# A change to a kernel

A Trainium2 kernel in raw Bass. Each change is traced through the code before it is run; then its result is given, and at the end why.

## The inputs

The reference program's inputs, by name, type and shape:

~~~text
x: float32 [128, 64, 128]
ctx_1024: float32 [128, 64, 128]
mask_1x1xSxS2_ik0: int32 [1, 1, 64, 64]
L0_attn_W_in: float32 [128, 512]
L0_attn_conv_w: float32 [4, 1, 256]
L0_attn_conv_b: float32 [256]
L0_attn_W_x: float32 [256, 96]
L0_attn_W_dt: float32 [64, 256]
L0_attn_b_dt: float32 [256]
L0_attn_A_log: float32 [256, 16]
L0_attn_D: float32 [256]
L0_attn_W_out: float32 [256, 128]
L0_xattn_Wq: float32 [128, 128]
L0_xattn_bq: float32 [128]
L0_xattn_Wk: float32 [128, 128]
L0_xattn_bk: float32 [128]
L0_xattn_Wv: float32 [128, 128]
L0_xattn_bv: float32 [128]
L0_xattn_Wo: float32 [128, 128]
L0_xattn_bo: float32 [128]
L0_ffn_weight: float32 [128, 128]
L0_ffn_aux_weight1: float32 [128, 128]
L0_ffn_aux_weight2: float32 [128, 128]
L0_ffn_bias: float32 [128]
~~~

## The kernel

This version passes the check below. Parts that the changes do not touch are left out, as marked.

~~~python
import numpy as np
import concourse.bass as bass
from concourse import mybir
from contextlib import ExitStack
def decoder_layer(nc, t, out_dram):
    F32, BF16, I32 = mybir.dt.float32, mybir.dt.bfloat16, mybir.dt.int32
    ALU, ACT, AX = mybir.AluOpType, mybir.ActivationFunctionType, mybir.AxisListType
    B, S, D = t["x"].shape
    P = 128
    NB = 8
    R = NB * S
    G = B // NB
    NP = R // P
    CH = t["L0_attn_W_out"].shape[0]
    NH2 = CH // P
    NS = t["L0_attn_A_log"].shape[1]
    KC = t["L0_attn_conv_w"].shape[0]
    DTR = t["L0_attn_W_dt"].shape[0]
    SSP = DTR + 2 * NS
    H = 16
    HD = D // H
    HP = H // 2
    NU = 2 * NP
    SP_ = KC - 1 + S
    VW = HD + 1
# ... lines 26 to 28 left out
    N4, C32 = 4, 32
    NQ = NS // N4
    NG = CH // C32
    STEPS = NQ * NG // 2
    HALF = STEPS // NH2
# ... lines 34 to 75 stand in the diff
        return (k * (STEPS // 2) + n // 2) % NST * 2 + n % 2
# ... lines 77 to 87 stand in the diff
        bank = bank_of(name, k)
        return before(k, bank) + [j[0] for j in jobs(k, bank)].index(name) + 1
    def read_before(name, bank, k):
        order = [j[0] for j in jobs(k)]
        return before(k, bank) + sum(j[1] == bank for j in jobs(k)[:order.index(name)])
    def added(eng, k, pair):
        if pair == 7:
            eng.wait_ge(work_ready, ready("y1", k + 1))
        elif pair == 3:
            eng.wait_ge(work_ready, ready("y0", k))
        else:
            eng.wait_ge(y_added, k * 6 + (pair if pair > 3 else pair + 1))
    def wait(eng, semaphore, value):
        if value > 0:
            eng.wait_ge(semaphore, value)
    ctx = ExitStack()
    with ctx:
        def sb(name, shape, dt=F32):
            return ctx.enter_context(nc.sbuf_tensor(name, shape, dt))
        def sem(name):
# ... lines 108 to 114 stand in the diff
        brows = sb("brows", [SSP, R], BF16)
        mhalf = sb("mhalf", [P, 2, NP])
        maski = sb("maski", [P, S], I32)
        maskneg = sb("maskneg", [P, S], BF16)
        w_in = sb("w_in", [P, 2 * CH])
        w_conv = sb("w_conv", [P, KC, CH])
        w_x = sb("w_x", [P, NH2, SSP])
# ... lines 122 to 136 left out
        kT = sb("kT", [P, NB, S])
        k_bd = sb("k_bd", [P, NB, HP, S])
        v_bd = sb("v_bd", [P, NB, HP, 2 * VW])
        th = sb("th", [P, NH2, R])
        h = sb("h", [P, 2, NH2, R])
        sg = sb("sg", [P, NH2, R])
        ssp = sb("ssp", [SSP + 1, 2, R])
        dt = sb("dt", [P, NH2, R])
        u = sb("u", [P, NH2, R])
# ... lines 146 to 152 stand in the diff
        yg = sb("yg", [P, NH2, R])
        x_res = sb("x_res", [P, NP, D])
        stats = sb("stats", [P, 3, NP, 6])
        mv = sb("mv", [P, 3, NP, 2])
        rstd = sb("rstd", [P, 4, 3, NP])
        eps = sb("eps", [P, 2, NP])
        zero = sb("zero", [P, 2, NP])
# ... lines 160 to 162 left out
        qT = sb("qT", [P, R])
        nmax = sb("nmax", [P, 2, H])
        pr = sb("pr", [P, 2, 2, R])
# ... lines 166 to 174 left out
        ps = ctx.enter_context(nc.psum_tensor("ps", [P, 8, 512], F32))
        da = ps[:, DA_BANK:DA_BANK + 2, :]
        bc_rows = nc.dram_tensor("bc_rows", [2, 2 * NS, R], F32, kind="Internal").ap()
        dt_rows = nc.dram_tensor("dt_rows", [2, NH2, P, R], F32, kind="Internal").ap()
        u_rows = nc.dram_tensor("u_rows", [2, NH2, P, R], F32, kind="Internal").ap()
        taps_in, bias_in, ssp_in, consts_in = sem("taps_in"), sem("bias_in"), sem("ssp_in"), sem("consts_in")
        x_loaded, ctx_loaded, xres_loaded = sem("x_loaded"), sem("ctx_loaded"), sem("xres_loaded")
        kbd_loaded = sem("kbd_loaded")
# ... lines 183 to 189 stand in the diff
        stored = sem("stored")
# ... lines 191 to 204 stand in the diff
        max_ready = sem("max_ready")
        scanned = sem("scanned")
        cs_ready = sem("cs_ready")
        ln_stats = [sem(f"ln{i}_stats") for i in range(3)]
        u_ready = sem("u_ready")
        dbu_ready = sem("dbu_ready")
        cs_pool = sem("cs_pool")
        ln_pow = [sem(f"ln{i}_pow") for i in range(3)]
        rstd_ready = [sem(f"ln{i}_rstd") for i in range(3)]
        r3_ready = sem("r3_ready")
# ... lines 215 to 222 left out
        def _(sp):
# ... lines 224 to 244 left out
            with nc.allow_non_contiguous_dma(reason="channels of small vectors go to the partitions"):
                for dst, src in for_taps:
                    sp.dma_start(dst, src).then_inc(taps_in, 16)
                sp.dma_start(x_in[:, :, :], x_rows[0]).then_inc(x_loaded, 16)
                sp.dma_start(brow[:, 0:CH], row(t["L0_attn_conv_b"], SSP)).then_inc(bias_in, 16)
                for dst, src in for_ssp:
                    sp.dma_start(dst, src).then_inc(ssp_in, 16)
                for dst, src in loads:
                    sp.dma_start(dst, src).then_inc(consts_in, 16)
            sp.dma_start(ctx_in[:, :, :], ctx_rows[0]).then_inc(ctx_loaded, 16)
            def spread_states(dst, first, group, loaded):
                for i in range(N4):
                    sp.dma_start(dst[i * C32:(i + 1) * C32, :],
                                 bc_rows[group % 2, first + i:first + i + 1, :].to_broadcast([C32, R])
                                 ).then_inc(loaded, 16)
            def spread_channels(dst, rows, group, half, loaded, blocks=slice(0, N4)):
                src = rows[group % 2, half].rearrange("(j c) r -> c j r", c=C32)[:, blocks, :]
# ... lines 262 to 273 stand in the diff
                                 kT[hh * HD:(hh + 1) * HD, :, :]).then_inc(kbd_loaded, 16)
            for k in range(-2, G + 3):
                kk = kinds(k)
                nxt = (k + 1) % 2
                if "S" in kk:
# ... lines 279 to 292 stand in the diff
                        load_keys(first)
                if "S" in kk:
                    wait(sp, exp_ready, k * STEPS * 2)
                    sp.wait_ge(dt_stored[1], (k + 1) * 16)
# ... lines 297 to 302 stand in the diff
                if "A" in kk:
                    sp.wait_ge(bank_read[bank_of("ssp", k)], read("ssp", k))
                    sp.dma_start(bc_rows[nxt], ssp[DTR:SSP, nxt, :]).then_inc(bc_stored, 16)
                if "V" in kk and k < G:
                    sp.wait_ge(o_ready, k - 2)
                    sp.dma_start(out_rows[k - 3], o[:, :, :]).then_inc(stored, 16)
                if k == -1:
                    sp.wait_ge(bank_read[bank_of("dt0", k)], read("dt0", k))
# ... lines 311 to 316 left out
                    spread_channels(dt_rep, dt_rows, 0, 0, dt_begun, slice(0, 2))
                    sp.wait_ge(u_stored[0], 16)
                    spread_channels(u_rep, u_rows, 0, 0, u_begun, slice(0, 2))
                    spread_channels(dt_rep, dt_rows, 0, 0, dt_loaded[0], slice(2, N4))
# ... lines 321 to 326 stand in the diff
                    sp.dma_start(u_rows[nxt, 1], u[:, 1, :]).then_inc(u_stored[1], 16)
                elif "A" in kk:
                    for c in range(NH2):
                        sp.wait_ge(bank_read[bank_of(f"dt{c}", k)], read(f"dt{c}", k))
# ... lines 331 to 333 left out
                    wait(sp, exp_ready, (k * STEPS + HALF) * 2)
                    sp.wait_ge(dt_stored[0], (k + 2) * 16)
                    spread_channels(dt_rep, dt_rows, k + 1, 0, dt_loaded[0])
                    wait(sp, dbu_ready, k * STEPS + HALF + 2)
                    sp.wait_ge(bc_stored, (k + 2) * 16)
                    spread_states(b_rep[:, 0, :], 0, k + 1, b_loaded[0])
                    sp.wait_ge(u_stored[0], (k + 2) * 16)
                    spread_channels(u_rep, u_rows, k + 1, 0, u_loaded[0])
                    sp.wait_ge(u_ready, (k + 1) * NH2 + 2)
                    sp.dma_start(u_rows[nxt, 1], u[:, 1, :]).then_inc(u_stored[1], 16)
# ... lines 344 to 349 stand in the diff
                if "V" in kk and k >= G:
                    sp.wait_ge(o_ready, k - 2)
                    sp.dma_start(out_rows[k - 3], o[:, :, :]).then_inc(stored, 16)
            sp.wait_ge(stored, (G + 1) * 16)
        @block.tensor
        def _(pe):
            mm = nc.tensor.matmul
            pe.wait_ge(pool_const, POOL_IDENT)
            def attention_weights():
                pe.wait_ge(consts_in, N_CONSTS * 16)
                pe.wait_ge(bank_read[bank_of("dt0", -1)], read("dt0", -1))
                pe.wait_ge(bank_read[bank_of("dt1", -1)], read("dt1", -1))
                for i in range(6):
                    last = nc.tensor.transpose(ps[:, 4 + i // 4, (i % 4) * P:(i % 4 + 1) * P], wraw[:, i, :], ident[:, :])
                last.then_inc(pe_const, 1)
# ... lines 365 to 367 left out
                mm(ps[:, 6, 0:D], fT[:, 1, :], wraw[:, 6, :], start=True, stop=True).then_inc(pe_const, 1)
                pe.wait_ge(act_const, 7)
                mm(ps[:, 7, 0:D], fT[:, 0, :], f_aux, start=True, stop=True).then_inc(pe_const, 1)
                pe.wait_ge(act_const, ACT_CONSTS)
                pe.wait_ge(dve_const, DVE_CONSTS)
            def iteration(k, par):
                kk = kinds(k)
                nxt = 1 - par
                def job(name):
                    wait(pe, bank_read[bank_of(name, k)], read(name, k) - 1)
                    return ps[:, bank_of(name, k), :]
                def wait_read(name):
                    pe.wait_ge(bank_read[bank_of(name, k)], read(name, k))
                def transposes(bank, src):
                    for i in range(NP):
                        last = nc.tensor.transpose(bank[:, i * P:(i + 1) * P], src[:, i, :], ident[:, :])
                    last.then_inc(work_ready, 1)
                def rows_times(bank, lhsT, weights, bias, residual=None):
                    mm(bank, ones_b[:, 0:P], brows[:, bias:bias + D].unsqueeze(1).to_broadcast([SSP, NP, D]),
                       start=True, stop=False, skip_group_check=True)
                    if residual is not None:
                        rows_of(bank, residual)
                    for i in range(NP):
                        last = mm(bank[:, i * D:(i + 1) * D], lhsT[:, i * P:(i + 1) * P], weights,
                                  start=False, stop=True, skip_group_check=True)
                    last.then_inc(work_ready, 1)
# ... lines 394 to 406 stand in the diff
                        mm(banks[c], identb[:, :], maskneg[:, :].unsqueeze(1).to_broadcast([P, H // 2, S]),
                           start=True, stop=False, skip_group_check=True)
                    for b in range(2):
                        for c in range(2):
# ... lines 411 to 420 stand in the diff
                    last.then_inc(work_ready, 1)
                def weigh_values(i):
                    bank = job(f"pv{i}")
                    wait_read(f"pt{2 * i}")
                    wait_read(f"pt{2 * i + 1}")
                    for c in range(HP):
                        src = prT[:, (2 * i + c // 4) % 3, :]
                        for b in range(2):
                            last = mm(bank[b * S:(b + 1) * S, c * 2 * VW:(c + 1) * 2 * VW],
                                      src[:, (c % 4) * P + b * S:(c % 4) * P + (b + 1) * S],
                                      v_bd[:, 2 * i + b, c, :], start=True, stop=True, skip_group_check=True)
                    last.then_inc(work_ready, 1)
                def base_y(half):
                    wait(pe, bank_read[Y_BANK], read("y0", k) if half == 1 else before(k, Y_BANK) + (1 if "T" in kk else 0))
                    mm(ps[:, Y_BANK, :], skip[:, half, :], h[:, par, half, :], start=True, stop=False,
                       skip_group_check=True)
                def add_y(pair, group):
                    for n in (2 * pair, 2 * pair + 1):
                        half, q, first = step_of(n)
                        for c in range(2):
                            j = first % 4 + c
                            last = mm(ps[j * C32:(j + 1) * C32, Y_BANK, :], ysel[:, :],
# ... lines 443 to 445 left out
                def piece(name):
                    first = name[-1] == "-"
                    name = name.strip("-")
                    kind, c = (name[:-1], int(name[-1])) if name[-1].isdigit() else (name, 0)
# ... lines 450 to 470 left out
                    if kind == "ssp":
# ... lines 472 to 477 left out
                        for c in range(NH2):
                            last = mm(bank[0:SSP, :], w_x[:, c, :], h[:, nxt, c, :], start=c == 0, stop=c == NH2 - 1)
# ... lines 480 to 491 left out
                    if kind == "v":
                        bank = job(name)
                        for b in range(NB):
                            for e in range(2):
                                last = mm(bank[e * S:(e + 1) * S, b * HP * HD:(b + 1) * HP * HD],
# ... lines 497 to 499 left out
                        last.then_inc(work_ready, 1)
                    if kind == "outp":
# ... lines 502 to 504 left out
                        wait_read("y1")
                        for i in range(NP):
                            for c in range(NH2):
                                last = mm(bank[:, i * D:(i + 1) * D], yg[:, c, i * P:(i + 1) * P], w_out[:, c, :],
                                          start=False, stop=c == NH2 - 1, skip_group_check=True)
                        last.then_inc(work_ready, 1)
                    if kind == "x1tr":
                        bank = job(name)
                        wait_read("outp")
                        transposes(bank, x1[:, nxt, :, :])
                    if kind == "qT":
# ... lines 516 to 523 stand in the diff
                        weigh_values(c)
                    if kind == "atr":
                        bank = job(name)
                        wait_read("pv3")
                        transposes(bank, att)
                    if kind == "wo":
                        bank = job(name)
                        wait_read("atr")
                        rows_times(bank, attT, wT[:, 3, :], CH, x1[:, par, :, :])
                    if kind == "x2tr":
                        bank = job(name)
                        wait_read("wo")
                        transposes(bank, x2)
                    if kind == "ffn":
                        bank = job(name)
# ... lines 539 to 551 stand in the diff
                        else:
# ... lines 553 to 567 stand in the diff
                        if kind in kk:
                            piece(name)
                    if k == -1 and n == 8:
                        attention_weights()
# ... lines 572 to 575 left out
        def _(act):
            A = nc.scalar.activation
            nc.scalar.preload_act_table_set("exp_and_others")
            act.wait_ge(pool_const, POOL_XTP)
            def attention_weights():
                act.wait_ge(consts_in, N_CONSTS * 16)
                for i in range(N4):
                    rows = slice(i * C32, (i + 1) * C32)
                    A(a_rep[rows, :, :], a_all[rows, :, :].rearrange("p g (q i) -> p g q i", i=N4)[:, :, :, i],
                      ACT.Exp).then_inc(act_const, 1)
                act.wait_ge(pe_const, 1)
                A(wT[:, :, :], ps[:, 4, :].rearrange("p (i d) -> p i d", i=4), ACT.Copy).then_inc(act_const, 1)
                A(fT, ps[:, 5, 0:2 * D].rearrange("p (i d) -> p i d", i=2), ACT.Copy).then_inc(act_const, 1)
                act.wait_ge(pe_const, 2)
                A(f_aux, ps[:, 6, 0:D], ACT.Copy).then_inc(act_const, 1)
# ... lines 591 to 598 left out
            def iteration(k, par):
                kk = kinds(k)
                nxt = 1 - par
                def work(name):
                    act.wait_ge(work_ready, ready(name, k))
# ... lines 604 to 606 left out
                def copy(name, dst, func=ACT.Copy, **kw):
                    src = work(name)
                    if len(dst.shape) == 3:
                        src = src.rearrange("p (i d) -> p i d", i=dst.shape[1])
                    A(dst, src, func, **kw).then_inc(bank_read[bank_of(name, k)], 1)
                def exp_da(n):
                    half, q, first = step_of(n)
                    if k == 0 and n == 0:
                        act.wait_ge(dt_begun, N4 * 16)
                    elif n % HALF == 0 or k == 0 and n == 1:
                        act.wait_ge(dt_loaded[half], (k + 1) * N4 * 16)
                    for c in range(2):
# ... lines 619 to 624 stand in the diff
                    elif group < G - 3:
                        act.wait_ge(rstd_ready[1], group + 2)
                    else:
                        act.wait_ge(rstd_ready[2], group - (G - 3) + 1)
                    for i in range(NP):
                        last = A(dst[:, i, :], src[:, i, :], ACT.Identity, bias=rstd[:, 3, w, i:i + 1],
# ... lines 631 to 639 stand in the diff
                            pair = (j - 3) // 2
                            act.wait_ge(work_ready, ready(f"pv{pair}", k - 1 if i == 3 else k))
                        copy(f"pt{j}", prT[:, j % 3, :])
                def tanh_conv0(it):
                    act.wait_ge(work_ready, ready("conv0", it))
                    A(th[:, 0, :], ps[:, bank_of("conv0", it), :], ACT.Tanh).then_inc(th_ready[0], 1)
# ... lines 646 to 650 left out
                def step_sizes():
                    wait(act, u_ready, (k + 1) * NH2)
                    for c in range(NH2):
                        wait(act, dt_stored[c], (k + 1) * 16)
                        A(dt[:, c, :], work(f"dt{c}"), ACT.Softplus).then_inc(bank_read[bank_of(f"dt{c}", k)], 1)
                def pieces_a(m):
                    if m == 3:
                        A(th[:, 1, :], work("conv1"), ACT.Tanh).then_inc(th_ready[1], 1)
                    if m == 5:
                        act.wait_ge(work_ready, ready("ssp", k))
                        A(ssp[0:SSP, nxt, :], ps[0:SSP, bank_of("ssp", k), :],
                          ACT.Copy).then_inc(bank_read[bank_of("ssp", k)], 1)
# ... lines 663 to 673 left out
                def copy_values():
                    v_new = work("v")
                    for e in range(2):
                        half = slice(e * S, (e + 1) * S)
                        last = A(v_bd[half, :, :, e * VW:e * VW + HD],
# ... lines 679 to 748 left out
                if k == 0:
                    act.wait_ge(dve_const, DVE_CONSTS)
                for m in range(STEPS):
                    if k == -1 and m == 11:
# ... lines 753 to 758 stand in the diff
                        pieces_s(m)
                    if "U" in kk:
                        pieces_u(m)
                    if "V" in kk and m == 10:
# ... lines 763 to 773 left out
        def _(dve):
            V = nc.vector
            count = {"steps": 0, "consts": 0}
            def const(ins):
                count["consts"] += 1
                ins.then_inc(dve_const, 1)
# ... lines 780 to 799 left out
            const(V.memset(w_dt[DTR:SSP, :], 0.0))
            dve.wait_ge(taps_in, N_TAPS * 16)
            for tap in range(KC):
                const(V.scalar_tensor_tensor(w_conv[:, tap, :], w_conv[:, tap, :], 0.5, w_in[:, 0:CH], ALU.mult, ALU.mult))
            assert count["consts"] == DVE_TAPS
            dve.wait_ge(bias_in, 16)
# ... lines 806 to 812 stand in the diff
            settle()
# ... lines 814 to 821 stand in the diff
            def attention_weights():
                dve.wait_ge(consts_in, N_CONSTS * 16)
                V.tensor_copy(bv_cols, bv[:, 0:1].to_broadcast([P, P])).then_inc(bv_ready, 1)
                const(V.tensor_scalar(maskneg[:, :], maski[:, :], 0, NEG, ALU.is_equal, ALU.mult))
                for c in range(NH2):
                    const(V.tensor_scalar(skip[:, c, :], ident[:, :], d_skip[:, c:c + 1], None, ALU.mult))
                dve.wait_ge(act_const, N4)
# ... lines 829 to 835 left out
            def iteration(k, par):
# ... lines 837 to 842 left out
                def work(name):
                    dve.wait_ge(work_ready, ready(name, k))
# ... lines 845 to 847 left out
                def statistics(w, src):
                    for i in range(NP):
                        last = V.bn_stats(stats[:, w, i, :], src[:, i, :])
                    step(last)
                    V.memset(unused[:, :], 0.0)
                    for i in range(NP):
                        last = V.bn_aggr(mv[:, w, i, :], stats[:, w, i, :])
                    last.then_inc(ln_stats[w], 1)
# ... lines 856 to 877 stand in the diff
                    bank = bank_of(f"pv{i}", weighed)
                    heads = ps[:, bank, 0:H * VW].rearrange("p (h d) -> p h d", d=VW)
                    step(V.reciprocal(rden[:, i % 2, :], heads[:, :, HD]))
                    V.tensor_tensor(att[:, i, :].rearrange("p (h d) -> p h d", d=HD), heads[:, :, 0:HD],
                                    rden[:, i % 2, :].unsqueeze(2).to_broadcast([P, H, HD]),
                                    ALU.mult).then_inc(bank_read[bank], 1)
                def scan(n):
                    if n % 2 == 0 and k * STEPS + n >= 2 * NST:
                        pair = n // 2 - NST
                        added(dve, k if pair >= 0 else k - 1, pair % (STEPS // 2))
                    for c in range(2):
                        dve.wait_ge(exp_ready, (k * STEPS + n) * 2 + c + 1)
                        if c == 0:
                            dve.wait_ge(dbu_ready, k * STEPS + n + 1)
                        V.tensor_tensor_scan(st[:, states(k, n), c * R:(c + 1) * R], da[:, c, :],
# ... lines 893 to 899 stand in the diff
                                    ALU.mult).then_inc(cs_ready, 1)
                def gate_y(half):
                    gated = k if half == 0 else k - 1
                    dve.wait_ge(bank_read[bank_of(f"gate{half}", gated)], read(f"gate{half}", gated))
                    V.tensor_tensor(yg[:, half, :], work(f"y{half}"), sg[:, half, :],
                                    ALU.mult).then_inc(bank_read[Y_BANK], 1)
                def first_norm():
                    statistics(0, rows(work("outp")))
                def second_norm():
                    statistics(1, rows(work("wo")))
                def third_norm(group):
                    dve.wait_ge(r3_ready, group + 1)
                    statistics(2, f)
                def end_t():
                    third_norm(k - 3)
# ... lines 915 to 930 stand in the diff
                    divide(2, step, k)
                    divide(3, step, k)
                    second_norm()
                    third_norm(k - 2)
                def silu_conv0(it):
                    dve.wait_ge(th_ready[0], it + 3)
                    dve.wait_ge(work_ready, ready("conv0", it))
                    V.scalar_tensor_tensor(h[:, it % 2, 0, :], th[:, 0, :], 1.0, ps[:, bank_of("conv0", it), :], ALU.add,
                                           ALU.mult).then_inc(bank_read[bank_of("conv0", it)], 1)
# ... lines 940 to 966 left out
                    if n == 8:
                        gate_y(0)
                def second_t(n):
                    if n == 0:
# ... lines 971 to 981 stand in the diff
                    end_t()
                    return
                if k > G:
                    if "U" in kk:
# ... lines 986 to 1016 left out
        def _(pool):
# ... lines 1018 to 1029 left out
            def iteration(k, par):
# ... lines 1031 to 1052 left out
                def third_norm(group):
                    pool.wait_ge(ln_stats[2], group + 1)
                    inverse_deviation(2, group - (G - 3))
                def dbu_of(n, group):
                    half, q, first = step_of(n)
                    if group == 0 and n == 0:
                        pool.wait_ge(u_begun, N4 * 16)
                    elif n % HALF == 0 or group == 0 and n == 1:
                        pool.wait_ge(u_loaded[half], (group + 1) * N4 * 16)
                    if half == 0 and n % 2 == 0:
                        pool.wait_ge(b_loaded[q], (group + 1) * N4 * 16)
                    wait(pool, scanned, (group * STEPS + n + 1 - NDB) * 2)
                    Q.tensor_tensor(dbu[:, (group * STEPS + n) % NDB, :].rearrange("p (c r) -> p c r", c=2), u_rep[:, first:first + 2, :],
                                    b_rep[:, q, :].unsqueeze(1).to_broadcast([P, 2, R]), ALU.mult).then_inc(dbu_ready, 1)
# ... lines 1067 to 1078 stand in the diff
                    Q.tensor_tensor(u[:, c, :], dt[:, c, :], h[:, group % 2, c, :], ALU.mult).then_inc(u_ready, 1)
                def add_ffn():
                    pool.wait_ge(bank_read[bank_of("ffn", k)], read("ffn", k))
                    wait(pool, o_ready, k - 2)
                    Q.tensor_tensor(f[:, :, :], x2[:, :, :], f[:, :, :], ALU.add).then_inc(r3_ready, 1)
                if k >= G:
# ... lines 1085 to 1093 left out
                for n in range(STEPS):
# ... lines 1095 to 1106 left out
                    if "U" in kk and n == 13:
                        add_ffn()
                    if "A" in kk and n == 15:
                        dbu_of(0, k + 1)
            over_groups(pool, iteration)
# ... lines 1112 to 1118 stand in the diff
        "L0_ffn_weight", "L0_ffn_aux_weight1", "L0_ffn_aux_weight2", "L0_ffn_bias"]
def kernel(**inputs):
    import numpy as _np
    import concourse.bacc as _bacc
    from concourse import mybir as _mybir
# ... lines 1124 to 1134 left out
~~~

## The check

Each version is built for the chip and then run in the instruction-level simulator with its race detector on. The run must end, and the outputs must be finite and agree with the reference within bounds. A version can fail by a data race, a semaphore race, a deadlock, NaN or inf, wrong values, a read of memory that it has not written, or a refusal by the build. The simulator fills memory that was never written with NaN and refuses most reads of bytes that still belong to an earlier tile.

## Change 1, to the kernel above

~~~diff
--- before.py
+++ after.py
@@ -34,42 +34,42 @@
     def step_of(n):
         half, q, pair = n // HALF, n % HALF // 2, n % 2
         return half, q, half * (NG // NH2) + 2 * pair
-    POOL_PAIRS = (0, 2, 4, 6)
-    C_PLACES = sorted({pair % NQ for pair in POOL_PAIRS})
+    POOL_C = (0, 1, 4, 5, 8, 9, 12, 13)
     def by_pool(n):
-        return n // 2 in POOL_PAIRS
+        return n in POOL_C
     def products(n, pool):
         return sum(by_pool(i) == pool for i in range(n))
     POOL_STEPS = products(STEPS, True)
     DVE_STEPS = STEPS - POOL_STEPS
+    C_PAIRS = [p for p in range(STEPS // 2) if not (by_pool(2 * p) and by_pool(2 * p + 1))]
     assert R == 512 and NH2 == 2 and NP == 4 and SSP == 96 and NS == 16 and STEPS == 16 and G % 2 == 0
     DA_BANK, C_BANK, Y_BANK = 0, 2, 3
     NST = 3
     NDB = 3
     PIECES = [
-        [("y1", 3, "T"), ("conv1-", 4, "A")],
+        [("sc6", 5, "U"), ("y1", 3, "T"), ("conv1-", 4, "A")],
         [("outp", 7, "T"), ("pt6", 5, "U"), ("pt7", 6, "U")],
         [("conv1", 4, "A")],
         [("pv3", 6, "U"), ("gate0", 5, "S"), ("x1tr", 7, "T")],
         [("ssp", 4, "A"), ("atr", 7, "U"), ("gate1", 6, "S")],
         [("wo", 7, "U"), ("qT", 5, "T"), ("dt0", 4, "A")],
-        [("sc0", 5, "T"), ("dt1", 7, "A")],
-        [("v", 4, "T")],
+        [("sc0-", 5, "T"), ("dt1", 7, "A")],
+        [("v", 4, "T"), ("sc0", 5, "T")],
         [("y0", 3, "S"), ("pt0", 5, "T"), ("pt1", 6, "T"), ("x2tr", 7, "U")],
-        [("ctr", 4, "S"), ("sc2", 5, "T")],
-        [("pv0", 4, "T"), ("ffn", 7, "U")],
+        [("ctr", 4, "S"), ("sc2-", 5, "T")],
+        [("pv0", 4, "T"), ("ffn", 7, "U"), ("sc2", 5, "T")],
         [("pt2", 5, "T"), ("pt3", 6, "T")],
-        [("xtr", 7, "B"), ("kT", 4, "S"), ("sc4", 5, "T")],
-        [("pv1", 4, "T"), ("conv0-", 7, "B")],
+        [("xtr", 7, "B"), ("kT", 4, "S"), ("sc4-", 5, "T")],
+        [("pv1", 4, "T"), ("sc4", 5, "T"), ("conv0-", 7, "B")],
         [("pt4", 5, "T"), ("pt5", 6, "T"), ("conv0", 7, "B")],
-        [("sc6", 5, "T"), ("pv2", 4, "T")]]
+        [("sc6-", 5, "T"), ("pv2", 4, "T")]]
     TAIL = [
-        [("y1", 3, "T"), ("outp", 7, "T"), ("pt6", 0, "U"), ("pt7", 1, "U"), ("pv3", 4, "U"), ("v", 2, "T"),
-         ("x1tr", 3, "T"), ("atr", 0, "U"), ("qT", 7, "T"), ("wo", 4, "U"), ("sc0", 5, "T"), ("sc2", 0, "T"),
-         ("sc4", 2, "T"), ("pt0", 7, "T"), ("pt1", 4, "T"), ("sc6", 5, "T"), ("x2tr", 4, "U"), ("pv0", 7, "T"),
-         ("pt2", 0, "T"), ("pt3", 1, "T"), ("ffn", 4, "U"), ("pv1", 7, "T"), ("pt4", 2, "T"), ("pt5", 3, "T"),
+        [("y1", 3, "T"), ("sc6", 5, "U"), ("outp", 7, "T"), ("pt6", 0, "U"), ("pt7", 1, "U"), ("pv3", 4, "U"), ("v", 2, "T"),
+         ("x1tr", 3, "T"), ("atr", 0, "U"), ("qT", 7, "T"), ("wo", 4, "U"), ("sc0-", 5, "T"), ("sc2-", 0, "T"), ("sc0", 5, "T"),
+         ("sc4-", 2, "T"), ("sc2", 0, "T"), ("pt0", 7, "T"), ("pt1", 4, "T"), ("sc6-", 5, "T"), ("sc4", 2, "T"), ("x2tr", 4, "U"),
+         ("pv0", 7, "T"), ("pt2", 0, "T"), ("pt3", 1, "T"), ("ffn", 4, "U"), ("pv1", 7, "T"), ("pt4", 2, "T"), ("pt5", 3, "T"),
          ("pv2", 7, "T")],
-        [("pt6", 0, "U"), ("pt7", 1, "U"), ("pv3", 4, "U"), ("atr", 2, "U"), ("wo", 7, "U"), ("x2tr", 3, "U"),
+        [("sc6", 5, "U"), ("pt6", 0, "U"), ("pt7", 1, "U"), ("pv3", 4, "U"), ("atr", 2, "U"), ("wo", 7, "U"), ("x2tr", 3, "U"),
          ("ffn", 5, "U")]]
     JOBS = [piece for slot in PIECES for piece in slot if piece[0][-1] != "-"]
     def states(k, n):
@@ -77,11 +77,13 @@
     def kinds(k):
         return "".join(c for c, first in (("B", -2), ("A", -1), ("S", 0), ("T", 1), ("U", 2), ("V", 3)) if first <= k < first + G)
     def jobs(k, bank=None):
-        return [j for j in (JOBS if k < G else TAIL[k - G] if k < G + 2 else []) if j[2] in kinds(k) and bank in (None, j[1])]
+        return [j for j in (JOBS if k < G else TAIL[k - G] if k < G + 2 else []) if j[0][-1] != "-" and j[2] in kinds(k) and bank in (None, j[1])]
     def before(k, bank=None):
         return sum(len(jobs(i, bank)) for i in range(-2, k))
     def bank_of(name, k):
         return next(j[1] for j in jobs(k) if j[0] == name)
+    def scored_in(i, it):
+        return it + 1 if i == 3 else it
     def ready(name, k):
         return before(k) + [j[0] for j in jobs(k)].index(name) + 1
     def read(name, k):
@@ -108,7 +110,6 @@
             return ctx.enter_context(nc.semaphore(name))
         ident = sb("ident", [P, P])
         identb = sb("identb", [P, P], BF16)
-        selc = sb("selc", [SSP, NQ, P])
         ysel = sb("ysel", [P, C32])
         ones_b = sb("ones_b", [SSP, R], BF16)
         bpart = sb("bpart", [SSP, R], BF16)
@@ -146,7 +147,7 @@
         dt_rep = sb("dt_rep", [P, NG, R])
         u_rep = sb("u_rep", [P, NG, R])
         b_rep = sb("b_rep", [P, NQ, R])
-        c_rep = sb("c_rep", [P, len(C_PLACES), R])
+        c_rep = sb("c_rep", [P, NQ, R])
         dbu = sb("dbu", [P, NDB, 2 * R])
         st = sb("st", [P, 2 * NST, 2 * R])
         brow, brest = st[0:SSP, 2 * NST - 1, 0:R], st[0:SSP, 2 * NST - 1, R:2 * R]
@@ -183,7 +184,7 @@
         bc_stored, dt_stored, u_stored = (sem("bc_stored"), [sem(f"dt_half{i}_stored") for i in range(NH2)],
                                            [sem(f"u_half{i}_stored") for i in range(NH2)])
         b_loaded = [sem(f"b{q}_loaded") for q in range(NQ)]
-        c_loaded = [sem(f"c{i}_loaded") for i in C_PLACES]
+        c_loaded = [sem(f"c{i}_loaded") for i in range(NQ)]
         dt_loaded = [sem(f"dt_half{i}_loaded") for i in range(NH2)]
         u_loaded = [sem(f"u_half{i}_loaded") for i in range(NH2)]
         dt_begun, u_begun = sem("dt_begun"), sem("u_begun")
@@ -191,14 +192,14 @@
         pool_const, act_const, dve_const, pe_const = (sem("pool_const"), sem("act_const"), sem("dve_const"),
                                                       sem("pe_const"))
         work_ready = sem("work_ready")
-        c_ready = sem("c_ready")
+        scored = sem("scored")
         y_added = sem("y_added")
         bank_read = {bank: sem(f"bank{bank}_read") for bank in range(8)}
         th_ready = [sem(f"th{c}_ready") for c in range(NH2)]
         tg_ready = sem("tg_ready")
         exp_ready = sem("exp_ready")
+        c_ready = sem("c_ready")
         f_ready = sem("f_ready")
-        pr_ready = sem("pr_ready")
         o_ready = sem("o_ready")
         dve_step = sem("dve_step")
         bv_ready = sem("bv_ready")
@@ -262,12 +263,11 @@
                 for i in range(N4):
                     sp.dma_start(dst[i * C32:(i + 1) * C32, half * N4 + blocks.start:half * N4 + blocks.stop, :],
                                  src).then_inc(loaded, 16)
-            def load_c(place, group):
-                q = C_PLACES[place]
-                last = max(pair for pair in POOL_PAIRS if pair % NQ == q)
+            def load_c(q, group):
                 if group > 0:
-                    sp.wait_ge(cs_pool, (group - 1) * POOL_STEPS + products(2 * last + 2, True))
-                spread_states(c_rep[:, place, :], NS + N4 * q, group, c_loaded[place])
+                    wait(sp, cs_pool, (group - 1) * POOL_STEPS + products(2 * (q + NQ) + 2, True))
+                    wait(sp, c_ready, (group - 1) * len(C_PAIRS) + sum(p <= q + NQ for p in C_PAIRS))
+                spread_states(c_rep[:, q, :], NS + N4 * q, group, c_loaded[q])
             def load_keys(first):
                 for hh in range(first, first + 4):
                     sp.dma_start(k_bd[hh * HD:(hh + 1) * HD, :, hh % HP, :],
@@ -279,14 +279,14 @@
                     wait(sp, dbu_ready, k * STEPS)
                     for q in (2, 3):
                         spread_states(b_rep[:, q, :], N4 * q, k, b_loaded[q])
-                    load_c(1, k)
+                    load_c(2, k)
                 if "A" in kk and k + 2 < G:
                     sp.wait_ge(bank_read[bank_of("xtr", k - 1)], read("xtr", k - 1))
                     sp.dma_start(x_in[:, :, :], x_rows[k + 2]).then_inc(x_loaded, 16)
                 if "T" in kk:
                     sp.wait_ge(bank_read[bank_of("kT", k - 1)], read("kT", k - 1))
                     if "U" in kk:
-                        sp.wait_ge(work_ready, ready("sc6", k - 1))
+                        sp.wait_ge(scored, (k - 1) * NP)
                     else:
                         sp.wait_ge(pool_const, POOL_CONSTS)
                     for first in range(0, H, 4):
@@ -297,6 +297,7 @@
                     spread_channels(dt_rep, dt_rows, k, 1, dt_loaded[1])
                     sp.wait_ge(u_stored[1], (k + 1) * 16)
                     spread_channels(u_rep, u_rows, k, 1, u_loaded[1])
+                    load_c(3, k)
                     if "T" in kk:
                         sp.wait_ge(bank_read[bank_of("outp", k)], read("outp", k))
                     sp.dma_start(x_res[:, :, :], x_rows[k]).then_inc(xres_loaded, 16)
@@ -321,6 +322,7 @@
                     spread_channels(u_rep, u_rows, 0, 0, u_loaded[0], slice(2, N4))
                     spread_states(b_rep[:, 1, :], N4, 0, b_loaded[1])
                     load_c(0, 0)
+                    load_c(1, 0)
                     sp.wait_ge(bank_read[bank_of("dt1", k)], read("dt1", k))
                     sp.dma_start(dt_rows[nxt, 1], dt[:, 1, :]).then_inc(dt_stored[1], 16)
                     sp.wait_ge(u_ready, 2)
@@ -344,6 +346,7 @@
                     wait(sp, dbu_ready, k * STEPS + HALF + 4)
                     spread_states(b_rep[:, 1, :], N4, k + 1, b_loaded[1])
                     load_c(0, k + 1)
+                    load_c(1, k + 1)
                 if "S" in kk and k + 1 < G:
                     sp.wait_ge(bank_read[bank_of("ctr", k)], read("ctr", k))
                     sp.dma_start(ctx_in[:, :, :], ctx_rows[k + 1]).then_inc(ctx_loaded, 16)
@@ -394,13 +397,13 @@
                 def rows_of(bank, src, first=False):
                     mm(bank, ident[:, :], src.rearrange("p i d -> p (i d)"), start=first, stop=False,
                        skip_group_check=True)
-                def scores(j):
-                    i = j // 2
-                    job(f"sc{j}")
-                    wait(pe, bank_read[bank_of(f"sc{j}", k) + 1], read_before(f"sc{j}", bank_of(f"sc{j}", k) + 1, k))
-                    first = bank_of(f"sc{j}", k)
+                def scores(i):
+                    name, it = f"sc{2 * i}", scored_in(i, k)
+                    first = bank_of(name, it)
+                    wait(pe, bank_read[first], read(name, it) - 1)
+                    wait(pe, bank_read[first + 1], before(it, first + 1) if it > k else read_before(name, first + 1, k))
                     banks = [ps[:, first, :], ps[:, first + 1, :]]
-                    if j == 0:
+                    if i == 0:
                         wait_read("qT")
                         pe.wait_ge(kbd_loaded, k * H * 16)
                     for c in range(2):
@@ -411,10 +414,18 @@
                             half = slice(c * HP * HD, (c + 1) * HP * HD)
                             last = mm(banks[c][b * S:(b + 1) * S, :], qT[half, (2 * i + b) * S:(2 * i + b + 1) * S],
                                       k_bd[half, 2 * i + b, :, :], start=False, stop=True, skip_group_check=True)
+                    last.then_inc(scored, 1)
+                def less_maxima(i):
+                    first = bank_of(f"sc{2 * i}", k)
+                    pe.wait_ge(max_ready, (k - (2 if i == 3 else 1)) * NP + i + 1)
+                    for c in range(2):
+                        last = mm(ps[:, first + c, :], ident[:, :],
+                                  nmax[:, i % 2, c * HP:(c + 1) * HP].unsqueeze(2).to_broadcast([P, HP, S]),
+                                  start=False, stop=True, skip_group_check=True)
                     last.then_inc(work_ready, 1)
                 def transpose_probs(j):
                     bank = job(f"pt{j}")
-                    pe.wait_ge(pr_ready, (k - (2 if j >= 6 else 1)) * NP + j // 2 + 1)
+                    wait_read(f"sc{j // 2 * 2}")
                     for c in range(HP // 2):
                         last = nc.tensor.transpose(bank[:, c * P:(c + 1) * P], pr[:, j // 2 % 2, j % 2, c * P:(c + 1) * P],
                                                    ident[:, :])
@@ -516,8 +527,10 @@
                         bank = job(name)
                         wait_read("x1tr")
                         mm(bank, wT[:, 0, :], x1T[:, :], start=True, stop=True).then_inc(work_ready, 1)
-                    if kind == "sc":
-                        scores(c)
+                    if kind == "sc" and first:
+                        scores(c // 2)
+                    if kind == "sc" and not first:
+                        less_maxima(c // 2)
                     if kind == "pt":
                         transpose_probs(c)
                     if kind == "pv":
@@ -539,13 +552,15 @@
                         wait_read("x2tr")
                         rows_times(bank, attT, w_ffn[:, :], CH + D)
                 def products_of(pair, group):
-                    end = 2 * pair + 2
-                    if by_pool(2 * pair):
-                        pe.wait_ge(cs_pool, group * POOL_STEPS + products(end, True))
-                    else:
-                        pe.wait_ge(cs_ready, group * DVE_STEPS + products(end, False))
+                    for by in {by_pool(2 * pair), by_pool(2 * pair + 1)}:
+                        if by:
+                            pe.wait_ge(cs_pool, group * POOL_STEPS + products(2 * pair + 2, True))
+                        else:
+                            pe.wait_ge(cs_ready, group * DVE_STEPS + products(2 * pair + 2, False))
                 if k >= G:
-                    for name, _, _ in jobs(k):
+                    for name, _, kind in TAIL[k - G] if k < G + 2 else []:
+                        if kind not in kk:
+                            continue
                         if name == "y1":
                             products_of(HALF - 1, k - 1)
                             add_y(HALF - 1, k - 1)
@@ -553,15 +568,11 @@
                             piece(name)
                     return
                 for n in range(STEPS):
-                    if "S" in kk and n % 2 == 0 and not by_pool(n):
-                        wait(pe, cs_ready, k * DVE_STEPS + products(n, False))
-                        mm(ps[:, C_BANK, :], selc[:, step_of(n)[1], :], ssp[0:SSP, par, :], start=True,
-                           stop=True).then_inc(c_ready, 1)
                     if "T" in kk and n == 0:
                         products_of(HALF - 1, k - 1)
                         add_y(HALF - 1, k - 1)
                     for pair in range(HALF - 1):
-                        if "S" in kk and n == 2 * pair + (3 if by_pool(2 * pair) else 2):
+                        if "S" in kk and n == 2 * pair + (3 if by_pool(2 * pair + 1) else 2):
                             products_of(pair, k)
                             add_y(pair, k)
                     for name, _, kind in PIECES[n]:
@@ -619,6 +630,10 @@
                         wait(act, scanned, (k * STEPS + n - 1) * 2 + c + 1)
                         A(batches(da[:, c, :])[:, :, 1:], batches(dt_rep[:, first + c, :])[:, :, 1:], ACT.Exp,
                           scale=a_rep[:, first + c, q:q + 1]).then_inc(exp_ready, 1)
+                def copy_c(pair):
+                    act.wait_ge(c_loaded[pair % NQ], (k + 1) * N4 * 16)
+                    wait(act, cs_ready, k * DVE_STEPS + products(2 * pair, False))
+                    A(ps[:, C_BANK, :], c_rep[:, pair % NQ, :], ACT.Copy).then_inc(c_ready, 1)
                 def normalise(w, group, src, dst, done):
                     if w < 2:
                         act.wait_ge(rstd_ready[w], group + 1)
@@ -631,9 +646,9 @@
                                  scale=rstd[:, 1, w, i:i + 1])
                     last.then_inc(done, 1)
                 def exp_probs(i):
-                    scored = k - 1 if i == 3 else k
-                    act.wait_ge(bank_read[bank_of(f"sc{2 * i}", scored)], read(f"sc{2 * i}", scored))
-                    A(pr[:, i % 2, :, :], pr[:, i % 2, :, :], ACT.Exp).then_inc(pr_ready, 1)
+                    act.wait_ge(work_ready, ready(f"sc{2 * i}", k))
+                    bank = bank_of(f"sc{2 * i}", k)
+                    A(pr[:, i % 2, :, :], ps[:, bank:bank + 2, :], ACT.Exp).then_inc(bank_read[bank], 1)
                 def copy_probs(i):
                     for j in (2 * i, 2 * i + 1):
                         if j >= 3:
@@ -753,6 +768,8 @@
                         attention_weights()
                     if "S" in kk:
                         exp_da(m)
+                    if "S" in kk and m % 2 == 0 and m // 2 in C_PAIRS:
+                        copy_c(m // 2)
                     if k == 0 and m == 0:
                         tanh_conv0(-1)
                     if "S" in kk and m != 5:
@@ -806,7 +823,6 @@
             const(V.tensor_scalar(brow[:, 0:CH], brow[:, 0:CH], 0.5, None, ALU.mult))
             bias_rows(slice(0, CH))
             assert count["consts"] == DVE_CONV
-            const(V.memset(selc[:, :, :], 0.0))
             const(V.memset(da, 0.0))
             V.memset(o[:, :, :], 0.0).then_inc(stored, 16)
             dve.wait_ge(pool_const, POOL_CONSTS)
@@ -814,8 +830,6 @@
             const(V.tensor_copy(identb[:, :], ident[:, :]))
             for e in range(2):
                 const(V.memset(v_bd[e * S:(e + 1) * S, :, :, e * VW + HD:e * VW + HD + 1], 1.0))
-            const(V.tensor_copy(selc[DTR:SSP, :, :].rearrange("p q (i c) -> p (q i) c", c=C32),
-                                ident[DTR:SSP, DTR + NS:SSP].unsqueeze(2).to_broadcast([2 * NS, NS, C32])))
             for i in range(N4):
                 rows = slice(i * C32, (i + 1) * C32)
                 const(V.tensor_copy(ysel[rows, :], ident[rows, rows]))
@@ -856,22 +870,15 @@
                 def silu(name, dst, tanh):
                     V.scalar_tensor_tensor(dst, tanh, 1.0, work(name), ALU.add,
                                            ALU.mult).then_inc(bank_read[bank_of(name, k)], 1)
-                def scores(i, it):
-                    scored = it - 1 if i == 3 else it
-                    dve.wait_ge(work_ready, ready(f"sc{2 * i}", scored))
-                    bank = bank_of(f"sc{2 * i}", scored)
-                    return bank, ps[:, bank:bank + 2, :].rearrange("p c (h s) -> p (c h) s", s=S)
                 def pair_max(i, it):
-                    _, src = scores(i, it)
+                    first = bank_of(f"sc{2 * i}", scored_in(i, it - 1 if i == 3 else it))
+                    dve.wait_ge(scored, (it - (2 if i == 3 else 1)) * NP + i + 1)
+                    if i >= 2:
+                        dve.wait_ge(work_ready, ready(f"sc{2 * i - 4}", it - 1 if i == 3 else it))
+                    elif it > 1:
+                        dve.wait_ge(work_ready, ready(f"sc{2 * i + 4}", it - 1 if i == 0 else it))
+                    src = ps[:, first:first + 2, :].rearrange("p c (h s) -> p (c h) s", s=S)
                     V.tensor_reduce(nmax[:, i % 2, :], src, AX.X, ALU.max, negate=True).then_inc(max_ready, 1)
-                def subtract_max(i, it):
-                    bank, src = scores(i, it)
-                    dve.wait_ge(max_ready, (it - (2 if i == 3 else 1)) * NP + i + 1)
-                    if i >= 2:
-                        dve.wait_ge(work_ready, ready(f"pt{2 * i - 3}", it - 1 if i == 3 else it))
-                    V.tensor_tensor(pr[:, i % 2, :, :].rearrange("p c (h s) -> p (c h) s", s=S), src,
-                                    nmax[:, i % 2, :].unsqueeze(2).to_broadcast([P, H, S]),
-                                    ALU.add).then_inc(bank_read[bank], 1)
                 def divide(i, step, it):
                     weighed = it - 1 if i == 2 else it
                     dve.wait_ge(work_ready, ready(f"pv{i}", weighed))
@@ -893,7 +900,7 @@
                                              dbu[:, (k * STEPS + n) % NDB, c * R:(c + 1) * R], 0.0, ALU.mult, ALU.add).then_inc(scanned, 1)
                 def times_c(n):
                     dve.wait_ge(scanned, (k * STEPS + n + 1) * 2)
-                    dve.wait_ge(c_ready, k * (DVE_STEPS // 2) + products(n, False) // 2 + 1)
+                    dve.wait_ge(c_ready, k * len(C_PAIRS) + C_PAIRS.index(n // 2) + 1)
                     both = st[:, states(k, n), :].rearrange("p (c r) -> p c r", c=2)
                     V.tensor_tensor(both, both,
                                     ps[:, C_BANK, :].unsqueeze(1).to_broadcast([P, 2, R]),
@@ -915,16 +922,13 @@
                     pair_max(3, k)
                     gate_y(1)
                     divide(2, step, k)
-                    subtract_max(3, k)
                     first_norm()
                     divide(3, step, k)
                     second_norm()
                     for i in range(3):
                         pair_max(i, k)
-                        subtract_max(i, k)
                     divide(0, step, k)
                     pair_max(3, k + 1)
-                    subtract_max(3, k + 1)
                     divide(1, step, k)
                     third_norm(k - 2)
                 def end_u():
@@ -971,11 +975,7 @@
                         gate_y(1)
                     if n == 1:
                         first_norm()
-                    if n in (7, 10, 13):
-                        subtract_max((n - 7) // 3, k)
                 def second_u(n):
-                    if n == 0:
-                        subtract_max(3, k)
                     if n == 5:
                         second_norm()
                 if k == G:
@@ -1067,12 +1067,10 @@
                 def times_c(n):
                     pool.wait_ge(scanned, (k * STEPS + n + 1) * 2)
                     pair = n // 2
-                    place = C_PLACES.index(pair % NQ)
-                    if n % 2 == 0:
-                        pool.wait_ge(c_loaded[place], (k + 1) * N4 * 16)
+                    pool.wait_ge(c_loaded[pair % NQ], (k + 1) * N4 * 16)
                     both = st[:, states(k, n), :].rearrange("p (c r) -> p c r", c=2)
                     Q.tensor_tensor(both, both,
-                                    c_rep[:, place, :].unsqueeze(1).to_broadcast([P, 2, R]), ALU.mult).then_inc(cs_pool, 1)
+                                    c_rep[:, pair % NQ, :].unsqueeze(1).to_broadcast([P, 2, R]), ALU.mult).then_inc(cs_pool, 1)
                 def step_input(c, group):
                     pool.wait_ge(bank_read[bank_of(f"dt{c}", group - 1)], read(f"dt{c}", group - 1))
                     wait(pool, u_stored[c], group * 16)
@@ -1112,7 +1110,7 @@
 N_TAPS, N_SSP, N_CONSTS = 2, 3, 20
 POOL_IDENT, POOL_XTP, POOL_CONSTS = 2, 3, 8
 ACT_CONSTS = 10
-DVE_SSP, DVE_TAPS, DVE_CONV, DVE_CONSTS = 4, 8, 17, 40
+DVE_SSP, DVE_TAPS, DVE_CONV, DVE_CONSTS = 4, 8, 17, 38
 _INS = ["x", "ctx_1024", "mask_1x1xSxS2_ik0", "L0_attn_W_in", "L0_attn_conv_w", "L0_attn_conv_b", "L0_attn_W_x",
         "L0_attn_W_dt", "L0_attn_b_dt", "L0_attn_A_log", "L0_attn_D", "L0_attn_W_out", "L0_xattn_Wq",
         "L0_xattn_bq", "L0_xattn_Wk", "L0_xattn_bk", "L0_xattn_Wv", "L0_xattn_bv", "L0_xattn_Wo", "L0_xattn_bo",
~~~

### Trace

1. Hunks in order.
 - `POOL_C` replaces `POOL_PAIRS`; `C_PAIRS` is new.
 - `PIECES` and `TAIL` split each score job into `scN-` (issue) and `scN` (counted). `sc6` becomes a "U" job, at the head of slot 0.
 - `jobs` drops dashed names; `scored_in` is new.
 - `selc` goes; `c_rep` grows to NQ places; `c_loaded` becomes four semaphores; `scored` is added, `pr_ready` removed.
 - SP: `load_c(q, group)`, four places; the key reload waits on `scored`.
 - PE: `scores(i)`, `less_maxima(i)`, the waits in `transpose_probs` and `products_of`, the tail loop; the `selc` matmul goes.
 - ACT: `copy_c`; `exp_probs` reads PSUM.
 - DVE: `subtract_max` goes; `pair_max` and the constants change.
 - Pool: `times_c` indexes `c_rep` by `pair % NQ`.

2. Product split. `POOL_C` holds n = 0,1,4,5,8,9,12,13, so pairs 0,2,4,6 stay with Pool and `C_PAIRS` = [1,3,5,7]. POOL_STEPS = DVE_STEPS = 8. `{by_pool(2 * pair), by_pool(2 * pair + 1)}` has one member per pair, so each `products_of` wait keeps its value. Nothing changes here.

3. Is a `c_rep` place overwritten while in use? For q=1, group k+1, SP waits `c_ready` at k*4+3, the copies of pairs 1,3,5; place 1's last reader is pair 5. For q=3 the threshold is 4 of the previous group, pair 7. For q=0 `cs_pool` is k*8+6, covering n=8,9; for q=2 it is 8 of 8. All four readers are covered. Space: `c_rep` gains 4096 bytes per partition and `selc` gives back 2048; the growth is small and the total cannot be formed.

4. Does the C bank hand over safely? ACT writes fp32 to `ps[:, C_BANK, :]`, which the Trainium skill's PSUM page allows. At m=2, `copy_c(1)` waits `c_loaded[1]` and `cs_ready` k*8+0; at m=14, `copy_c(7)` waits k*8+6, after steps 10 and 11. DVE's `times_c(14)` waits `c_ready` k*4+4. Reader and writer alternate. Place 3 comes from `load_c(3, k)` before m=6's copy, and SP's printed waits above it need only earlier work. No cycle is visible.

5. Constants on DVE: one `selc` memset and one `selc` tensor_copy leave, both after `assert count["consts"] == DVE_CONV`; 40 becomes 38. Closed.

6. Score banks. Main-loop `sc0-` (n=6) writes banks 5 and 6. Bank 5 waits for `read("sc0", k) - 1`, which is qT's read; bank 6 for gate1's read. `sc6-` at n=15 uses `scored_in(3, k)` = k+1 and waits for every bank 5 and 6 job of iteration k. `less_maxima` adds with `start=False` on columns the score group already wrote, and no other matmul uses those banks between. Accumulation holds.

7. `nmax` reuse. `pair_max(2)` waits for `sc0`, `pair_max(3)` for the previous `sc2`, `pair_max(0)` for the previous `sc4`, `pair_max(1)` for `sc6` of this iteration. For the third score at it=2, `scored` must reach (2-2)*4+4 = 4, and `less_maxima(3)` at k=2 waits `max_ready` 4. Consistent. `pr[:, i % 2]` is rewritten only after a `sc` job that PE issues behind the older transposes; the skill's TensorE page says matmuls complete in program order. Closed, provided that each `ready("sc..")` value really names that matmul.

8. Does the `work_ready` numbering match PE issue order? `ready` counts positions in `jobs(k)`. Slot 0 is now `[("sc6", 5, "U"), ("y1", 3, "T"), ("conv1-", 4, "A")]`, so for 2 <= k < G `ready("sc6", k)` is before(k)+1 and `ready("y1", k)` is before(k)+2. PE, however, runs `if "T" in kk and n == 0:` with `add_y(HALF - 1, k - 1)` ahead of the `PIECES[n]` loop.

9. Who increments for y1? The end of `add_y` and part of `piece` are left out. The printed tail settles it: for `name == "y1"` it runs only `products_of` and `add_y`, and `piece(name)` stands under `else:`. `added` waits for pair 7 on `work_ready`. The tail's `y1` could become ready only through an increment in `add_y`, so main-loop `add_y` at n=0 makes one too, before `less_maxima(3)` makes its own.

10. Trip k=2, with b = before(2) (first U iteration; G >= 4, since a main-loop "V" branch is written under `k < G` and V starts at 3). PE finishes `add_y(7, 1)`: `work_ready` = b+1. PE then waits `max_ready` 4 and runs two matmuls into banks 5 and 6; the last brings b+2. ACT's `exp_probs(3)` executes `act.wait_ge(work_ready, ready(f"sc{2 * i}", k))`, value b+1. It is released by y1, with the two `less_maxima` matmuls still outstanding.

11. Does another wait hold ACT? `exp_probs` has no `max_ready` wait, and its call site is left out. It must precede pt6 (n=1), because `transpose_probs` waits for `sc6`'s bank read, which `exp_probs` increments. A wait on conv1 (n=2, after pt6 on PE) therefore cannot stand ahead of it without a hang. Only outp lies between `sc6` and pt6, and the printed ACT lines show no wait on it there. So ACT reads `ps[:, bank:bank + 2, :]` while PE writes both banks. The skill's PSUM page calls a TensorE write meeting a ScalarE access on one bank and quadrant a collision that hardware does not arbitrate. Early reads would also see scores without the maxima.

12. The other side of the swap: DVE's `gate_y(1)` waits b+2, so y1 now waits for `less_maxima(3)`, which waits for `pair_max(3, k)`. That would hang if `pair_max(3, k)` followed `gate_y(1)` on DVE. The main-loop call of `pair_max` is left out. The old `subtract_max(3, k)` stood in `second_u` at n=0 and needed the maximum earlier, and the printed `end_t` puts `pair_max(3, k)` before `gate_y(1)`. A hang is possible but not shown.

13. Tail: `TAIL[0]` lists `y1` before `sc6`, the order in which the loop issues them, so numbering is right there. `sc0-`, `sc2-` and `sc4-` take bank pairs 5/6, 0/1 and 2/3 behind their reads. `end_t` computes `pair_max(3, k + 1)` for `sc6` of the last list. Closed.

14. Weighing: C loads, the C bank, `nmax` and the tail hold. The main loop swaps the `work_ready` numbers of `sc6` and `y1`, so `exp_probs(3)` has nothing ordering it after `less_maxima(3)` from k=2 on. That is an unordered PSUM read against PE writes. The forecast is a data race on banks 5 and 6, with a hang over `gate_y(1)` as the lesser possibility.

Verdict before the run: it fails with a data race (chance of passing: 8 in 100).

### Result

The version failed with a data race.

~~~text
PsumBankConflict: PSUM bank conflict (core 0): Activation READ(ps) and the earlier DVE READ(ps) both use PSUM bank 5, partitions 0-31, and nothing orders them: the earlier instruction is DVE instruction #155 and engine Activation is only synchronized with DVE instructions through #152.
Prior Instruction I-9857 : DVE TensorReduce wait:S[work_ready]>=37 out=[dt.float32@nmax_set+16:[[32, 128], [1, 16]]] in=[dt.float32@ps_set+2560:[[4096, 128], [64, 16], [1, 64]]] op=AluOpType.max axis=AxisListType.X negate=True  update:S[max_ready]++1
Current Instruction I-7153 : ACT Activation wait:S[work_ready]>=48 out=[dt.float32@pr_set+1024:[[2048, 128], [1, 1024]]] in=[dt.float32@ps_set+2560:[[4096, 128], [1, 1024]], 0, 1, 0] func=ActivationFunctionType.Exp  update:S[bank5_read]++1
~~~

## Trying a fix

Steps 8 to 11 hold. before(2) is 47, so ACT's wait for 48 is `ready("sc6", 2)`, a count `y1` supplies. DVE's wait for 37 is `ready("sc2", 1)`, in `pair_max(3, 2)`. Listing `y1` before `sc6` restores issue order, which mends every consumer.

~~~diff
--- before.py
+++ after.py
@@ -48,5 +48,5 @@
     NDB = 3
     PIECES = [
-        [("sc6", 5, "U"), ("y1", 3, "T"), ("conv1-", 4, "A")],
+        [("y1", 3, "T"), ("sc6", 5, "U"), ("conv1-", 4, "A")],
         [("outp", 7, "T"), ("pt6", 5, "U"), ("pt7", 6, "U")],
         [("conv1", 4, "A")],
~~~

At k=2 `y1` becomes 48 and `sc6` 49, so `exp_probs(3)` follows `less_maxima(3)`, which waits for `pair_max(3, 2)`. `gate_y(1)` no longer needs `sc6`, which removes the possible hang of step 12. Each bank keeps its job order, and neither totals nor memory change. The left-out calls of `pair_max` and `exp_probs`, and a later fault that this stop hid, remain the risk; a pass is more likely than not. Chance of passing: 82 in 100.

The patched version passed the check.

The run confirms the renumbering in the simulator; the patched version was not run on a chip. The patch cures the fault: it makes `ready` agree with the order in which PE issues the two jobs. No part of the change is given up, and the waits of `exp_probs(3)` and `gate_y(1)` both take their right counts. The tail already listed `y1` first, and the printed lines show no other place to mend.

## Why change 1 failed

The rule that decides the case is in the code: `ready` turns a position in the job list into a semaphore value, so the list must match the order in which PE issues the jobs, `add_y` outside the loop included.

In the first kernel `exp_probs` waited for the bank read that DVE's `subtract_max` incremented. The change removed that protection and left the `work_ready` count alone to order ACT.

A run on a chip could go wrong, depending on timing (not run): the Trainium skill's PSUM page reports ScalarE and VectorE reads of one bank and quadrant colliding with an error and wrong data, and ACT could also exponentiate scores without the maxima subtracted.

The trace in hindsight. The forecast of a data race was right, and steps 8 to 10 decided it. The trace named the writes of `less_maxima(3)` against ACT's read; the message caught the read by `pair_max(3, 2)` instead, another victim of the same swapped number.

Step 9 inferred y1's increment from the tail, and the message and the passing run agree with that inference. Step 11 rested on a left-out call site of `exp_probs`; the message shows that the read was reached with nothing else ordering it. Step 12's hang rested on a left-out call of `pair_max`; the run reported the conflict instead. In the patched version `gate_y(1)` waits for y1 at b+1, which does not depend on `less_maxima(3)`, so that hang is absent.

To carry over. When a change moves or adds an entry in a list whose positions become semaphore values, or moves the place where a listed job is issued, compare the list with the real issue order on the incrementing engine, including any job issued outside the list's loop.
